# A change to a kernel

A Trainium2 kernel in raw Bass for eight cores. Each change is traced through the code before it is run; then its result is given, and at the end why.

## The inputs

The reference program's inputs, by name, type and shape, before any split over the cores:

~~~text
x: float32 [64, 64, 112, 112]
L0_conv_weight: float32 [64, 64]
L0_conv_bias: float32 [64]
L0_conv_offsets: int32 [64, 2]
L1_conv_weights: float32 [64, 8]
~~~

## The kernel

This version passes the check below. Lines that stand in the diff are not repeated here, as marked.

~~~python
from contextlib import ExitStack
import concourse.bass as bass
from concourse import mybir
import numpy as np
CORES = 8
P = 128
C = 64
BATCH, H, W = 64, 112, 112
IMAGES = BATCH // CORES
HALVES = P // C
IMAGE = C * H * W
SHARE = IMAGES * IMAGE
NORM_GROUPS = 32
MEMBERS = P // NORM_GROUPS
PAD = 3
HALO = -(-(PAD * W + PAD) // 64) * 64
BANK = 512
PAIRS = IMAGES // 2
PLANE = H * W
PIECE = 4 * W
PIECES = PLANE // PIECE
GROUP_PIECES = 2
GROUP = GROUP_PIECES * PIECE
GROUPS = PLANE // GROUP
CHUNK_GROUPS = 2
CHUNK = CHUNK_GROUPS * GROUP
CHUNK_PIECES = CHUNK // PIECE
# ... lines 28 to 48 stand in the diff
IDENTITY, SAME_GROUP, FIRST_TAP = 0, P, 2 * P
PARITY = FIRST_TAP + TAP_COLUMNS
ROW_LIMIT = PARITY + HALVES
SIGNS = ROW_LIMIT + HALVES
W0_ROW = SIGNS + MEMBERS - 1
# ... lines 54 to 60 stand in the diff
    x_pairs = x[HALO:HALO + SHARE].rearrange("(n p f) -> n p f", n=PAIRS, p=P)
    x_elements = x.rearrange("(n o) -> n o", o=1)
    out_pairs = out.rearrange("b c h w -> (b c h w)").rearrange("(n p f) -> n p f", n=PAIRS, p=P)
    channel_offsets = offsets.rearrange("(c h) d -> c h d", h=HALVES)[:, 0, :]
    channel_parameters = parameters.rearrange("(c h) d -> c h d", h=HALVES)[:, 0, :]
    with ExitStack() as ctx:
        def sb(name, shape, dt=f32):
            return ctx.enter_context(nc.sbuf_tensor(name, shape, dt))
        def sem(name):
            return ctx.enter_context(nc.semaphore(name))
        pairs = [sb(f"pairs{b}", [P, PLANE]) for b in range(PAIR_BUFS)]
        shifted = [sb(f"shifted{j}", [P, CHUNK]) for j in range(CHUNKS)]
        square_out = sb("square_out", [P, GROUP])
        params = sb("params", [P, PARAMETERS])
        identity = sb("identity", [P, C])
        group_mean = sb("group_mean", [P, C])
        group_share = sb("group_share", [P, C])
        w0_unmoved = sb("w0_unmoved", [P, C])
        w0_moved = sb("w0_moved", [P, C])
        w1_blocks = sb("w1_blocks", [P, C])
        w0_plain = sb("w0_plain", [P, 2, C])
        w0_swapped = sb("w0_swapped", [P, 2, C])
# ... lines 83 to 89 stand in the diff
        moments = sb("moments", [P, 3])
# ... lines 91 to 97 stand in the diff
        offs_f = sb("offs_f", [P, 2])
        flat_shift = sb("flat_shift", [P, 1])
        unmoved = sb("unmoved", [P, 1])
        to_other = sb("to_other", [P, 1])
        gather_shift = sb("gather_shift", [P, 1])
        start = sb("start", [P, CHUNKS], i32)
        index = sb("index", [P, PAIRS, CHUNKS], i32)
# ... lines 105 to 113 stand in the diff
        starts_ready, index_ready, shifted_cleared = sem("starts_ready"), sem("index_ready"), sem("shifted_cleared")
        x_loaded = [[sem(f"x_loaded{b}_{j}") for j in range(CHUNKS)] for b in range(PAIR_BUFS)]
        stored = [[sem(f"stored{b}_{j}") for j in range(CHUNKS)] for b in range(PAIR_BUFS)]
# ... lines 117 to 131 stand in the diff
            return n // PAIR_BUFS + 1
        def chunk_span(j):
            return slice(j * CHUNK, (j + 1) * CHUNK)
        def pieces_of(t, g):
# ... lines 136 to 143 stand in the diff
        chains.append(("x1", PAIRS - 1))
        def x_chain(n):
            return chains.index(("x", n))
# ... lines 147 to 198 stand in the diff
            for j in range(CHUNKS):
                nc.gpsimd.memset(shifted[j][:], 0.0).then_inc(shifted_cleared, 1)
            pool.wait_ge(matrices_ready, 1)
            for j in range(TAPS):
                nc.gpsimd.tensor_scalar(w1_diagonals[:, j, :], identity[:], column(W1_ROW + j), 1.0,
                                        ALU.mult, ALU.mult).then_inc(w1_spread, 1)
            pool.wait_ge(shifted_cleared, CHUNKS)
            for n in range(PAIRS):
                pool.wait_ge(index_ready, n + 1)
                pool.wait_ge(x_loaded[n % PAIR_BUFS][GATHER_AFTER], 16 * pair_uses(n))
                for j in range(CHUNKS):
                    if n > 0:
                        pool.wait_ge(l0_filled, (n - 1) * GROUPS + (j + 1) * CHUNK_GROUPS)
                    nc.gpsimd.indirect_dma_start(
                        shifted[j][:], None, x_elements,
                        bass.IndirectOffsetOnAxis(ap=index[:, n, j:j + 1], axis=0),
                        bounds_check=SHARE + 2 * HALO - 1, oob_is_err=False).then_inc(gathered[j], 16)
        @block.scalar
        def _(act):
            def square(n, g):
                t = n * GROUPS + g
                act.wait_ge(l0_added, t + 1)
                if t > 0:
                    act.wait_ge(squares_summed, t)
# ... lines 223 to 235 stand in the diff
            def x1_root(n):
                act.wait_ge(variance_ready, x1_chain(n) + 1)
# ... lines 238 to 272 stand in the diff
            def then(ins):
                nonlocal steps
                steps += 1
                ins.then_inc(dve_step, 1)
                dve.wait_ge(dve_step, steps)
            V = nc.vector
            V.memset(to_other[LOW, :], float(C * PLANE))
            V.memset(to_other[HIGH, :], -float(C * PLANE))
            dve.wait_ge(offsets_loaded, 32)
            then(V.tensor_copy(offs_f[:], offs[:]))
            then(V.scalar_tensor_tensor(flat_shift[:], offs_f[:, 0:1], float(W), offs_f[:, 1:2], ALU.mult, ALU.add))
            then(V.tensor_scalar(unmoved[:], flat_shift[:], 0.0, None, ALU.is_equal))
            then(V.scalar_tensor_tensor(gather_shift[:], unmoved[:], SKIPPED, flat_shift[:], ALU.mult, ALU.add))
            then(V.tensor_tensor(gather_shift[:], gather_shift[:], to_other[:], ALU.add))
            dve.wait_ge(starts_ready, 1)
            for n in range(PAIRS):
                V.tensor_scalar(index[:, n, :], start[:], gather_shift[:], float(n * HALVES * IMAGE),
                                ALU.add, ALU.add).then_inc(index_ready, 1)
            dve.wait_ge(params_loaded, 32)
            V.tensor_scalar(identity[:], params[:, IDENTITY:IDENTITY + P:HALVES], 1.0, None, ALU.mult)
            V.tensor_scalar(group_mean[:], params[:, SAME_GROUP:SAME_GROUP + P:HALVES], 1 / HALVES, None, ALU.mult)
            V.tensor_scalar(group_share[:], params[:, SAME_GROUP:SAME_GROUP + P:HALVES], 1 / (HALVES * PLANE), None,
                            ALU.mult).then_inc(matrices_ready, 1)
            for side in range(2):
                for k in range(PAD):
                    past, op = ((0.0, ALU.is_lt), (float(PAD - 1), ALU.is_gt))[side]
                    V.tensor_scalar(row_mask[:, side, k:k + 1], offs_f[:, 0:1], float(k), past, ALU.add, op)
                    V.tensor_scalar(col_mask[:, side, k:k + 1], offs_f[:, 1:2], float(k), past, ALU.add, op)
            w0_rows = params[:, W0_ROW:W0_ROW + C]
            then(V.tensor_scalar(w0_unmoved[:], w0_rows, unmoved[:], None, ALU.mult))
            then(V.tensor_tensor(w0_moved[:], w0_rows, w0_unmoved[:], ALU.subtract))
            def piece_stats(n, k):
                if k % CHUNK_PIECES == 0:
                    dve.wait_ge(x_loaded[n % PAIR_BUFS][k // CHUNK_PIECES], 16 * pair_uses(n))
                return V.bn_stats(bn[:, k, :], pair(n)[:, k * PIECE:(k + 1) * PIECE])
            def x_moments():
                then(V.bn_aggr(moments[:, 0:2], bn[:].rearrange("p k s -> p (k s)")))
                V.tensor_scalar(moments[:, 2:3], column(SIGNS), moments[:, 0:1], None, ALU.mult) \
                    .then_inc(moments_ready, 1)
            def next_pieces(n, first, end):
                for k in range(first, end):
                    ins = piece_stats(n, k)
                    if k == PIECES - 1:
                        then(ins)
                        x_moments()
# ... lines 318 to 325 stand in the diff
                then(V.tensor_tensor(x_small[:, 0, :], stats[:, :, 2], stats[:, :, 2], ALU.mult))
                V.scalar_tensor_tensor(x_small[:, 1, :], x_small[:, 0, :], EPS, stats[:, :, 1], ALU.add, ALU.add) \
                    .then_inc(variance_ready, 1)
            def x_weights(n):
                s = x_small
                dve.wait_ge(root_ready, x_chain(n) + 1)
                then(V.reciprocal(s[:, 0, :], s[:, 2, :]))
                then(V.tensor_tensor(s[:, 3, :], s[:, 0, :], s[:, 1, :], ALU.mult))
                then(V.scalar_tensor_tensor(s[:, 4, :], s[:, 3, :], -0.5, s[:, 0, :], ALU.mult, ALU.mult))
                then(V.scalar_tensor_tensor(s[:, 5, :], s[:, 4, :], 1.5, s[:, 0, :], ALU.add, ALU.mult))
                V.scalar_tensor_tensor(w0_plain[:, n % 2, :], w0_unmoved[:], s[:, 5, 0:1], identity[:],
                                       ALU.mult, ALU.add)
                V.tensor_scalar(w0_swapped[:, n % 2, :], w0_moved[:], s[:, 5, 1:2], None, ALU.mult) \
# ... lines 339 to 347 stand in the diff
                V.reduce_sum(x1_totals[:], x1_sums[:, n % 2, :, :], AX).then_inc(moments_ready, 1)
# ... lines 349 to 355 stand in the diff
                V.tensor_scalar(s[:, 1:2], s[:, 4:5], -1.0, EPS, ALU.mult, ALU.add).then_inc(variance_ready, 1)
            def x1_weights(n):
                s = x1_small
                dve.wait_ge(root_ready, x1_chain(n) + 1)
                then(V.reciprocal(s[:, 0:1], s[:, 2:3]))
                then(V.scalar_tensor_tensor(s[:, 3:4], s[:, 0:1], s[:, 1:2], s[:, 0:1], ALU.mult, ALU.mult))
                then(V.tensor_scalar(s[:, 4:5], s[:, 3:4], -0.5, 1.5, ALU.mult, ALU.add))
                then(V.tensor_tensor(s[:, 5:6], s[:, 0:1], s[:, 4:5], ALU.mult))
                V.scalar_tensor_tensor(w1_scaled[:, n % 2, :], w1_blocks[:], s[:, 5:6], identity[:],
# ... lines 365 to 372 stand in the diff
                for side, at in ((0, 0), (1, CHUNKS - 1)):
                    if j == at:
                        first = side * (CHUNK - PAD * W)
                        outer = shifted[j][:, first:first + PAD * W].rearrange("p (h w) -> p h w", w=W)
                        then(V.copy_predicated(outer, row_mask[:, side, :].unsqueeze(2).to_broadcast([P, PAD, W]),
                                               mean.to_broadcast([P, PAD, W])))
                columns = bass.AP(tensor=shifted[j], offset=0,
                                  ap=[[CHUNK, P], [W, CHUNK_ROWS], [W - PAD, 2], [1, PAD]])
                V.copy_predicated(
                    columns, col_mask[:].unsqueeze(1).to_broadcast([P, CHUNK_ROWS, 2, PAD]),
                    mean.unsqueeze(3).to_broadcast([P, CHUNK_ROWS, 2, PAD])).then_inc(edges_fixed, 1)
# ... lines 384 to 397 stand in the diff
            x_bias(0)
            edge(0, 1)
            for n in range(PAIRS):
# ... lines 401 to 410 stand in the diff
                    if n > 1:
                        if g == 0:
                            x1_moments(n - 1)
                        if g == 1:
                            x1_variance(n - 1)
                        if g == 2:
                            x1_weights(n - 1)
                        if g == 3:
                            x1_bias(n - 1)
# ... lines 420 to 428 stand in the diff
                    taken += STATS_BETWEEN[0]
                    x1_variance(0)
                    next_pieces(1, taken, taken + STATS_BETWEEN[1])
                    taken += STATS_BETWEEN[1]
                    dve.wait_ge(w1_taken, 1)
                    x1_weights(0)
                    x1_bias(0)
                    next_pieces(1, taken, PIECES)
                    x_variance(1)
                    edge(1, 0)
                    x_weights(1)
                    x_bias(1)
                    edge(1, 1)
            x1_moments(PAIRS - 1)
# ... lines 443 to 586 stand in the diff
    same_group = np.kron(np.eye(NORM_GROUPS), np.ones((MEMBERS, MEMBERS)))
    first_tap = (partition // HALVES * TAP_STRIDE * HALVES + half)[:, None]
    taps = (np.arange(TAP_COLUMNS)[None, :] - (TAPS - 1) * HALVES - first_tap) % P == 0
    parity = np.stack([half == 0, half == 1], axis=1)
    far = 4 * H
    limits = np.stack([np.where(half == 0, 0, -far), np.where(half == 1, PAD - 1, far)], axis=1)
    signs = np.array([[1, 1, -1, -1], [1, -1, 1, -1], [1, -1, -1, 1]])[:, member].T
    return np.concatenate([np.eye(P), same_group, taps, parity, limits, signs], axis=1).astype(np.float32)
def kernel(**inputs):
    import concourse.bacc as bacc
    from concourse.bass_utils import run_bass_kernel_spmd
    nc = bacc.Bacc("TRN2", target_bir_lowering=False, num_devices=CORES)
    w0, w1, b0, offsets = (np.repeat(np.asarray(inputs[name]), HALVES, axis=0) for name in
                           ("L0_conv_weight", "L1_conv_weights", "L0_conv_bias", "L0_conv_offsets"))
    shared = {"in_offsets": offsets,
              "in_parameters": np.concatenate([_constants(), w0, w1, b0[:, None]], axis=1)}
    x = np.ascontiguousarray(inputs["x"]).reshape(-1)
    around = np.zeros(HALO, x.dtype)
    x = np.concatenate([around, x, around])
    per_core = [{"in_x": x[c * SHARE:(c + 1) * SHARE + 2 * HALO], **shared}
                for c in range(CORES)]
    args = [nc.dram_tensor(name, a.shape, mybir.dt.from_np(a.dtype), kind="ExternalInput").ap()
            for name, a in per_core[0].items()]
    out = nc.dram_tensor("out", (IMAGES, C, H, W), mybir.dt.float32, kind="ExternalOutput").ap()
    build(nc, *args, out)
    results = run_bass_kernel_spmd(nc, per_core, core_ids=list(range(CORES))).results
    return np.concatenate([r["out"] for r in results])
~~~

## The check

Each version is built for the chip and then run in the instruction-level simulator with its race detector on. The run must end, and the outputs must be finite and agree with the reference within bounds. A version can fail by a data race, a semaphore race, a deadlock, NaN or inf, wrong values, a read of memory that it has not written, or a refusal by the build. The simulator fills memory that was never written with NaN and refuses most reads of bytes that still belong to an earlier tile.

## Change 1, to the kernel above

~~~diff
--- before.py
+++ after.py
@@ -28,21 +28,21 @@
 CHUNK_ROWS = CHUNK // W
 CHUNKS = PLANE // CHUNK
 PAIR_BUFS = 3
-SLOTS = 3
+L0_SLOTS, L1_BANKS = 2, 3
 LOW, HIGH = slice(0, C), slice(C, P)
-LAYER1_AFTER = [(0,) * 14, (1,) * 11 + (0,) * 3, (0,) * 3 + (1,) * 11, (1,) * 14]
-LAYER1_BETWEEN = 3
-STATS_AFTER = [(0, 0, 0, 0, 2, 2, 0, 0, 2, 2, 0, 0, 2, 2), (2, 2, 2, 2, 2, 2, 2, 2, 3, 3, 3, 3, 0, 0),
-               (2, 2, 2, 2, 2, 2, 2, 2, 3, 3, 3, 3, 0, 0), (0,) * 14]
+DUOS_AFTER = [(0,) * 7, (0, 1, 0, 1, 0, 1, 0), (1,) * 7, (1,) * 7]
+DUOS_BETWEEN = 2
+STATS_AFTER = [(0, 0, 0, 0, 2, 2, 0, 0, 2, 2, 0, 0, 2, 2), (2, 2, 2, 3, 3, 3, 3, 3, 3, 4, 0, 0, 0, 0),
+               (2, 2, 2, 3, 3, 3, 3, 3, 3, 4, 0, 0, 0, 0), (0,) * 14]
 STATS_BETWEEN = (4, 4)
 GATHER_AFTER = 4
 LOADS_AFTER = 3
-LAST_STATS_AFTER = 1
+STORES_AHEAD = 2
 EPS = 1e-5
 SKIPPED = float(1 << 25)
 assert PLANE % CHUNK == 0 and PIECE <= BANK and IMAGES * IMAGE + 2 * HALO < 1 << 24
 assert all(sum(pieces) == PIECES for pieces in STATS_AFTER[1:-1])
-assert sum(sum(counts) for counts in LAYER1_AFTER) + LAYER1_BETWEEN <= PAIRS * GROUPS
+assert CHUNK_GROUPS == 2 and sum(sum(duos) for duos in DUOS_AFTER) + DUOS_BETWEEN == (PAIRS - 1) * CHUNKS - 2
 TAPS = 8
 TAP_STRIDE = TAPS // 2
 TAP_COLUMNS = P + (TAPS - 1) * HALVES
@@ -54,7 +54,7 @@
 W1_ROW = W0_ROW + C
 BIAS = W1_ROW + TAPS
 PARAMETERS = BIAS + 1
-SWAPPED_MEAN, GROUP_BIAS, SWAPPED_STATS = 3, 4, 8
+PLAIN_STATS, SWAPPED_STATS, PLAIN_MEAN, SWAPPED_MEAN, GROUP_BIAS = 0, 4, 8, 9, 10
 def build(nc, x, offsets, parameters, out):
     f32, i32 = mybir.dt.float32, mybir.dt.int32
     ALU, ACT, AX = mybir.AluOpType, mybir.ActivationFunctionType, mybir.AxisListType.X
@@ -83,7 +83,7 @@
         w1_scaled = sb("w1_scaled", [P, 2, C])
         minus_bias0 = sb("minus_bias0", [P, 2, 1])
         bias_and_mean = sb("bias_and_mean", [P, 1])
-        bias1 = sb("bias1", [P, 2, 1])
+        bias1 = sb("bias1", [P, 2, 2])
         shift_guess = sb("shift_guess", [P, 2, 1])
         group_bias = sb("group_bias", [P, 1])
         bn = sb("bn", [P, PIECES, 6])
@@ -91,7 +91,7 @@
         x1_sums = sb("x1_sums", [P, 2, 2, GROUPS])
         x1_totals = sb("x1_totals", [P, 2])
         x_stats = sb("x_stats", [P, 2, 2, 3])
-        x1_stats = sb("x1_stats", [P, 2])
+        x1_stats = sb("x1_stats", [P, 3])
         x_small = sb("x_small", [P, 6, 2])
         x1_small = sb("x1_small", [P, 6])
         offs = sb("offs", [P, 2], i32)
@@ -105,9 +105,9 @@
         col_mask = sb("col_mask", [P, 2, PAD], i32)
         row_mask = sb("row_mask", [P, 2, PAD], i32)
         w1_diagonals = pairs[PAIR_BUFS - 1][:, 0:TAPS * C].rearrange("p (j c) -> p j c", j=TAPS)
-        slots = [ctx.enter_context(nc.psum_tensor(f"slot{s}", [P, GROUP_PIECES, BANK], f32)) for s in range(SLOTS)]
-        stats_ps = ctx.enter_context(nc.psum_tensor("stats_ps", [P, BANK], f32))
-        mean_ps = ctx.enter_context(nc.psum_tensor("mean_ps", [P, BANK], f32))
+        slots = [ctx.enter_context(nc.psum_tensor(f"slot{s}", [P, GROUP_PIECES, BANK], f32)) for s in range(L0_SLOTS)]
+        l1_banks = [ctx.enter_context(nc.psum_tensor(f"l1_bank{b}", [P, BANK], f32)) for b in range(L1_BANKS)]
+        small_ps = ctx.enter_context(nc.psum_tensor("small_ps", [P, BANK], f32))
         params_loaded, offsets_loaded = sem("params_loaded"), sem("offsets_loaded")
         matrices_ready, w1_spread, w1_placed = sem("matrices_ready"), sem("w1_spread"), sem("w1_placed")
         w1_taken = sem("w1_taken")
@@ -117,15 +117,17 @@
         gathered = [sem(f"gathered{j}") for j in range(CHUNKS)]
         edges_fixed = sem("edges_fixed")
         x_summed, l0_filled, l1_filled = sem("x_summed"), sem("l0_filled"), sem("l1_filled")
-        l0_added, l1_evacuated = sem("l0_added"), sem("l1_evacuated")
+        l0_added, l1_evacuated, l1_added = sem("l0_added"), sem("l1_evacuated"), sem("l1_added")
         squares_summed = sem("squares_summed")
-        moments_ready, stats_ready = sem("moments_ready"), sem("stats_ready")
+        moments_ready, plain_stats, stats_ready = sem("moments_ready"), sem("plain_stats"), sem("stats_ready")
+        plain_mean = sem("plain_mean")
         variance_ready, root_ready = sem("variance_ready"), sem("root_ready")
         weights_ready, mean_ready, bias_ready = sem("weights_ready"), sem("mean_ready"), sem("bias_ready")
         dve_step = sem("dve_step")
         def column(at):
             return params[:, at:at + 1]
         bias_in = column(BIAS)
+        STORE = 3 * 16
         def pair(n):
             return pairs[n % PAIR_BUFS]
         def pair_uses(n):
@@ -136,8 +138,8 @@
             return t[:, g * GROUP:(g + 1) * GROUP].rearrange("p (b c) -> p b c", b=GROUP_PIECES)
         def shifted_pieces(g):
             return pieces_of(shifted[g // CHUNK_GROUPS], g % CHUNK_GROUPS)
-        def products_in(slot):
-            return slots[slot][:, :, 0:PIECE]
+        def slot_of(t):
+            return slots[t % L0_SLOTS][:, :, 0:PIECE]
         chains = [("x", 0), ("x1", 0), ("x", 1)]
         for n in range(2, PAIRS):
             chains += [("x", n), ("x1", n - 1)]
@@ -147,52 +149,67 @@
         def x1_chain(n):
             return chains.index(("x1", n))
         TOTAL = PAIRS * GROUPS
-        following = {}
-        order, done = [], 0
-        for n in range(PAIRS):
-            for g in range(GROUPS):
-                count = LAYER1_AFTER[n][g]
-                following[n, g] = range(done, done + count)
-                order += [(0, n * GROUPS + g)] + [(1, t) for t in following[n, g]]
-                done += count
-            if n == 0:
-                between = range(LAYER1_BETWEEN)
-                order += [(1, t) for t in between]
-                done = LAYER1_BETWEEN
-        rest = range(done, TOTAL)
-        order += [(1, t) for t in rest]
-        place = {item: k for k, item in enumerate(order)}
-        def slot_of(layer, t):
-            return place[layer, t] % SLOTS
+        duo_after, first = {}, DUOS_BETWEEN
+        for n in range(1, PAIRS):
+            for i in range(CHUNKS):
+                if DUOS_AFTER[n][i]:
+                    duo_after[n, 2 * i] = first
+                    first += 1
+        between, leftover, last = range(DUOS_BETWEEN), range(first, TOTAL // 2 - CHUNKS), range(TOTAL // 2 - CHUNKS,
+                                                                                                TOTAL // 2)
+        piece_order = []
+        for d in range(TOTAL // 2):
+            steps = ((0, 0), (0, 1), (1, 0), (1, 1)) if d in duo_after.values() else ((0, 0), (1, 0), (0, 1), (1, 1))
+            piece_order += [(2 * d + side, k) for side, k in steps]
+        place = {piece: q for q, piece in enumerate(piece_order)}
+        def taken_by_vector(t):
+            return t >= TOTAL - GROUPS and t % 2 == 1
+        def evacuations(q):
+            by_vector = sum(taken_by_vector(t) for t, k in piece_order[:q])
+            return q - by_vector, by_vector
+        def bank_of(t, k):
+            return l1_banks[place[t, k] % L1_BANKS][:, 0:PIECE]
+        def piece_of(n, g, k):
+            return pieces_of(pair(n), g)[:, k, :]
         block = ctx.enter_context(nc.Block())
         @block.sync
         def _(sp):
             def load(n, j):
                 if n >= PAIR_BUFS:
-                    sp.wait_ge(stored[n % PAIR_BUFS][j], 16 * pair_uses(n - PAIR_BUFS))
+                    sp.wait_ge(stored[n % PAIR_BUFS][j], STORE * pair_uses(n - PAIR_BUFS))
                 elif n == PAIR_BUFS - 1 and j == 0:
                     sp.wait_ge(w1_placed, 1)
                 sp.dma_start(pair(n)[:, chunk_span(j)], x_pairs[n, :, chunk_span(j)]) \
                     .then_inc(x_loaded[n % PAIR_BUFS][j], 16)
             def store(n, j):
-                sp.wait_ge(l1_evacuated, n * GROUPS + (j + 1) * CHUNK_GROUPS)
-                sp.dma_start(out_pairs[n, :, chunk_span(j)], pair(n)[:, chunk_span(j)]) \
-                    .then_inc(stored[n % PAIR_BUFS][j], 16)
+                by_scalar, by_vector = evacuations(2 * GROUP_PIECES * (n * CHUNKS + j + 1))
+                sp.wait_ge(l1_evacuated, by_scalar)
+                if by_vector:
+                    sp.wait_ge(l1_added, by_vector)
+                plain, swapped = (slice(g * GROUP, (g + 1) * GROUP) for g in (2 * j, 2 * j + 1))
+                done = stored[n % PAIR_BUFS][j]
+                sp.dma_start(out_pairs[n, :, plain], pair(n)[:, plain]).then_inc(done, 16)
+                sp.dma_start(out_pairs[n, LOW, swapped], pair(n)[HIGH, swapped]).then_inc(done, 16)
+                sp.dma_start(out_pairs[n, HIGH, swapped], pair(n)[LOW, swapped]).then_inc(done, 16)
+            for rows in (LOW, HIGH):
+                sp.dma_start(params[rows, :], channel_parameters).then_inc(params_loaded, 16)
             for n in range(PAIR_BUFS):
                 if n == 1:
                     sp.wait_ge(gathered[LOADS_AFTER], 16)
                 for j in range(CHUNKS):
                     load(n, j)
             for n in range(PAIR_BUFS, PAIRS):
-                for j in range(CHUNKS):
-                    store(n - PAIR_BUFS, j)
-                    load(n, j)
+                for j in range(CHUNKS + STORES_AHEAD):
+                    if j < CHUNKS:
+                        store(n - PAIR_BUFS, j)
+                    if j >= STORES_AHEAD:
+                        load(n, j - STORES_AHEAD)
             for n in range(PAIRS - PAIR_BUFS, PAIRS):
                 for j in range(CHUNKS):
                     store(n, j)
             for b in range(PAIR_BUFS):
                 for j in range(CHUNKS):
-                    sp.wait_ge(stored[b][j], 16 * len(range(b, PAIRS, PAIR_BUFS)))
+                    sp.wait_ge(stored[b][j], STORE * len(range(b, PAIRS, PAIR_BUFS)))
         @block.gpsimd
         def _(pool):
             nc.gpsimd.iota(start[:], [[CHUNK, CHUNKS]], base=HALO, channel_multiplier=PLANE).then_inc(starts_ready, 1)
@@ -223,13 +240,17 @@
                 nc.scalar.activation(pieces_of(square_out, 0), pieces_of(pair(n), g), ACT.Square,
                                      bias=shift_guess[:, n % 2, :],
                                      accum_out=x1_sums[:, n % 2, 1, g:g + 1]).then_inc(squares_summed, 1)
-            def layer1(t):
+            def layer1(t, k):
                 n, g = divmod(t, GROUPS)
-                if g == 0:
+                if g == 0 and k == 0:
                     act.wait_ge(bias_ready, x1_chain(n) + 1)
-                act.wait_ge(l1_filled, t + 1)
-                nc.scalar.activation(pieces_of(pair(n), g), products_in(slot_of(1, t)), ACT.Identity,
-                                     bias=bias1[:, n % 2, :]).then_inc(l1_evacuated, 1)
+                act.wait_ge(l1_filled, place[t, k] + 1)
+                nc.scalar.activation(piece_of(n, g, k), bank_of(t, k), ACT.Identity,
+                                     bias=bias1[:, n % 2, t % 2:t % 2 + 1]).then_inc(l1_evacuated, 1)
+            def duo(d):
+                for t, k in piece_order[4 * d:4 * d + 4]:
+                    if not taken_by_vector(t):
+                        layer1(t, k)
             def x_root(n):
                 act.wait_ge(variance_ready, x_chain(n) + 1)
                 nc.scalar.activation(x_small[:, 2, :], x_small[:, 1, :], ACT.Sqrt).then_inc(root_ready, 1)
@@ -238,35 +259,36 @@
                 nc.scalar.activation(x1_small[:, 2:3], x1_small[:, 1:2], ACT.Sqrt).then_inc(root_ready, 1)
             for rows in (LOW, HIGH):
                 act.dma_start(offs[rows, :], channel_offsets).then_inc(offsets_loaded, 16)
-            for rows in (LOW, HIGH):
-                act.dma_start(params[rows, :], channel_parameters).then_inc(params_loaded, 16)
             act.wait_ge(w1_placed, 1)
-            nc.scalar.activation(w1_blocks[:], mean_ps[:, 0:C], ACT.Identity).then_inc(w1_taken, 1)
+            nc.scalar.activation(w1_blocks[:], slots[0][:, 0, 0:C], ACT.Identity).then_inc(w1_taken, 1)
             x_root(0)
             for n in range(PAIRS):
                 for g in range(GROUPS):
-                    if g == 2 and n > 1:
-                        x1_root(n - 1)
-                    if g == GROUPS - 1 and 0 < n < PAIRS - 1:
-                        x_root(n + 1)
                     if g > 0:
                         square(n, g - 1)
                     elif n > 1:
                         square(n - 1, GROUPS - 1)
-                    for t in following[n, g]:
-                        layer1(t)
+                    if g == 2 and n > 1:
+                        x1_root(n - 1)
+                    if g == 11 and 0 < n < PAIRS - 1:
+                        x_root(n + 1)
+                    at, side = g - g % 2, g % 2
+                    if (n, at) in duo_after:
+                        for k in range(GROUP_PIECES):
+                            layer1(2 * duo_after[n, at] + side, k)
                 if n == 0:
                     square(0, GROUPS - 1)
                     x1_root(0)
-                    for t in between:
-                        if t == LAYER1_BETWEEN - 1:
-                            x_root(1)
-                        layer1(t)
+                    for d in between:
+                        duo(d)
+                    x_root(1)
             square(PAIRS - 1, GROUPS - 1)
-            for t in rest:
-                if t == TOTAL - GROUPS:
+            for d in leftover:
+                if d == leftover[-1]:
                     x1_root(PAIRS - 1)
-                layer1(t)
+                duo(d)
+            for d in last:
+                duo(d)
         @block.vector
         def _(dve):
             steps = 0
@@ -318,8 +340,8 @@
             def x_variance(n):
                 stats = x_stats[:, n % 2, :, :]
                 dve.wait_ge(stats_ready, x_chain(n) + 1)
-                V.tensor_copy(stats[:, 0, :], stats_ps[:, 0:3])
-                then(V.tensor_copy(stats[:, 1, :], mean_ps[:, SWAPPED_STATS:SWAPPED_STATS + 3]))
+                V.tensor_copy(stats[:, 0, :], small_ps[:, PLAIN_STATS:PLAIN_STATS + 3])
+                then(V.tensor_copy(stats[:, 1, :], small_ps[:, SWAPPED_STATS:SWAPPED_STATS + 3]))
                 V.scalar_tensor_tensor(shift_guess[:, n % 2, :], stats[:, 0, 0:1], -1.0, group_bias[:],
                                        ALU.mult, ALU.subtract)
                 V.tensor_tensor(bias_and_mean[:], bias_in, stats[:, 0, 0:1], ALU.add)
@@ -339,9 +361,8 @@
                     .then_inc(weights_ready, 1)
             def x_bias(n):
                 dve.wait_ge(mean_ready, x_chain(n) + 1)
-                V.scalar_tensor_tensor(minus_bias0[:, n % 2, :], mean_ps[:, 0:1],
-                                       stats_ps[:, SWAPPED_MEAN:SWAPPED_MEAN + 1], bias_and_mean[:],
-                                       ALU.add, ALU.subtract).then_inc(bias_ready, 1)
+                V.tensor_tensor(minus_bias0[:, n % 2, :], small_ps[:, PLAIN_MEAN:PLAIN_MEAN + 1], bias_and_mean[:],
+                                ALU.subtract).then_inc(bias_ready, 1)
                 dve.wait_ge(bias_ready, x_chain(n) + 1)
             def x1_moments(n):
                 dve.wait_ge(squares_summed, (n + 1) * GROUPS)
@@ -349,7 +370,8 @@
             def x1_variance(n):
                 s = x1_small
                 dve.wait_ge(stats_ready, x1_chain(n) + 1)
-                then(V.tensor_copy(x1_stats[:], stats_ps[:, 0:2]))
+                V.tensor_copy(x1_stats[:, 2:3], small_ps[:, SWAPPED_STATS:SWAPPED_STATS + 1])
+                then(V.tensor_copy(x1_stats[:, 0:2], small_ps[:, PLAIN_STATS:PLAIN_STATS + 2]))
                 then(V.tensor_tensor(s[:, 0:1], x1_stats[:, 0:1], shift_guess[:, n % 2, :], ALU.add))
                 then(V.scalar_tensor_tensor(s[:, 4:5], s[:, 0:1], s[:, 0:1], x1_stats[:, 1:2],
                                             ALU.mult, ALU.subtract))
@@ -365,8 +387,10 @@
                                        ALU.mult, ALU.add).then_inc(weights_ready, 1)
             def x1_bias(n):
                 dve.wait_ge(mean_ready, x1_chain(n) + 1)
-                V.tensor_tensor(bias1[:, n % 2, :], x1_stats[:, 0:1], mean_ps[:, 0:1], ALU.subtract) \
-                    .then_inc(bias_ready, 1)
+                V.tensor_tensor(bias1[:, n % 2, 0:1], x1_stats[:, 0:1], small_ps[:, PLAIN_MEAN:PLAIN_MEAN + 1],
+                                ALU.subtract)
+                V.tensor_tensor(bias1[:, n % 2, 1:2], x1_stats[:, 2:3], small_ps[:, SWAPPED_MEAN:SWAPPED_MEAN + 1],
+                                ALU.subtract).then_inc(bias_ready, 1)
             def edge(n, j):
                 dve.wait_ge(gathered[j], 16 * (n + 1))
                 mean = x_stats[:, n % 2, 1, 0:1].unsqueeze(2)
@@ -384,14 +408,19 @@
             def layer0(n, g):
                 t = n * GROUPS + g
                 dve.wait_ge(l0_filled, t + 1)
-                V.tensor_scalar(pieces_of(pair(n), g), products_in(slot_of(0, t)), minus_bias0[:, n % 2, :], None,
+                V.tensor_scalar(pieces_of(pair(n), g), slot_of(t), minus_bias0[:, n % 2, :], None,
                                 ALU.subtract, ALU.add, accum_out=x1_sums[:, n % 2, 0, g:g + 1]).then_inc(l0_added, 1)
+            def layer1(t, k):
+                n, g = divmod(t, GROUPS)
+                dve.wait_ge(l1_filled, place[t, k] + 1)
+                V.tensor_scalar(piece_of(n, g, k), bank_of(t, k), bias1[:, n % 2, 1:2], None,
+                                ALU.add).then_inc(l1_added, 1)
             for k in range(PIECES):
                 ins = piece_stats(0, k)
             then(ins)
             x_moments()
             dve.wait_ge(stats_ready, 1)
-            then(V.tensor_copy(group_bias[:], stats_ps[:, GROUP_BIAS:GROUP_BIAS + 1]))
+            then(V.tensor_copy(group_bias[:], small_ps[:, GROUP_BIAS:GROUP_BIAS + 1]))
             x_variance(0)
             x_weights(0)
             edge(0, 0)
@@ -401,10 +430,6 @@
                 has_next = n + 1 < PAIRS
                 taken = 0
                 for g in range(GROUPS):
-                    if g == GROUPS - 1 and n > 0 and has_next:
-                        x_variance(n + 1)
-                        edge(n + 1, 0)
-                        x_weights(n + 1)
                     layer0(n, g)
                     if g % CHUNK_GROUPS == 0 and 2 <= g // CHUNK_GROUPS + 2 < CHUNKS:
                         edge(n, g // CHUNK_GROUPS + 2)
@@ -420,9 +445,16 @@
                     if has_next:
                         next_pieces(n + 1, taken, taken + STATS_AFTER[n][g])
                         taken += STATS_AFTER[n][g]
-                        if g == GROUPS - 1 and n > 0:
-                            x_bias(n + 1)
-                            edge(n + 1, 1)
+                        if n > 0:
+                            if g == 10:
+                                x_variance(n + 1)
+                            if g == 11:
+                                x_weights(n + 1)
+                                edge(n + 1, 0)
+                            if g == 12:
+                                x_bias(n + 1)
+                            if g == GROUPS - 1:
+                                edge(n + 1, 1)
                 if n == 0:
                     x1_moments(0)
                     next_pieces(1, taken, taken + STATS_BETWEEN[0])
@@ -443,144 +475,170 @@
             x1_variance(PAIRS - 1)
             x1_weights(PAIRS - 1)
             x1_bias(PAIRS - 1)
+            for t, k in piece_order:
+                if taken_by_vector(t):
+                    layer1(t, k)
         @block.tensor
         def _(pe):
-            waiting = None
-            def slot_free(layer, t):
-                before = place[layer, t] - SLOTS
-                if before >= 0:
-                    used_by, number = order[before]
-                    pe.wait_ge(l1_evacuated if used_by else l0_added, number + 1)
+            beside = None
             def from_shifted(t, k):
                 n, g = divmod(t, GROUPS)
                 if k == 0:
                     if g % CHUNK_GROUPS == 0:
                         pe.wait_ge(edges_fixed, n * CHUNKS + g // CHUNK_GROUPS + 1)
                     pe.wait_ge(x_summed, t + 1)
-                into, weight = products_in(slot_of(0, t))[:, k, :], w0_swapped[:, n % 2, :]
+                into, weight = slot_of(t)[:, k, :], w0_swapped[:, n % 2, :]
                 piece = shifted_pieces(g)[:, k, :]
                 nc.tensor.matmul(into[HIGH, :], weight[LOW, :], piece[LOW, :], start=False, stop=True)
                 ins = nc.tensor.matmul(into[LOW, :], weight[HIGH, :], piece[HIGH, :], start=False, stop=True)
                 if k == GROUP_PIECES - 1:
                     ins.then_inc(l0_filled, 1)
+            def layer1(t, k):
+                n, g = divmod(t, GROUPS)
+                if g == 0 and k == 0:
+                    pe.wait_ge(weights_ready, x1_chain(n) + 1)
+                if place[t, k] >= L1_BANKS:
+                    by_scalar, by_vector = evacuations(place[t, k] - L1_BANKS + 1)
+                    pe.wait_ge(l1_evacuated, by_scalar)
+                    if by_vector:
+                        pe.wait_ge(l1_added, by_vector)
+                into, weight, piece = bank_of(t, k), w1_scaled[:, n % 2, :], piece_of(n, g, k)
+                to_low, to_high = (LOW, HIGH) if t % 2 == 0 else (HIGH, LOW)
+                nc.tensor.matmul(into[to_low, :], weight[LOW, :], piece[LOW, :], start=True, stop=True)
+                nc.tensor.matmul(into[to_high, :], weight[HIGH, :], piece[HIGH, :], start=True, stop=True) \
+                    .then_inc(l1_filled, 1)
+            def in_swapped_tiles(k):
+                if beside is not None:
+                    work, t = beside
+                    work(t, k)
             def layer0(n, g):
-                nonlocal waiting
+                nonlocal beside
                 t = n * GROUPS + g
                 if g == 0:
                     pe.wait_ge(weights_ready, x_chain(n) + 1)
-                slot_free(0, t)
+                if t >= L0_SLOTS:
+                    pe.wait_ge(l0_added, t - L0_SLOTS + 1)
                 weight = w0_plain[:, n % 2, :]
                 for k in range(GROUP_PIECES):
-                    into, piece = products_in(slot_of(0, t))[:, k, :], pieces_of(pair(n), g)[:, k, :]
+                    into, piece = slot_of(t)[:, k, :], piece_of(n, g, k)
                     nc.tensor.matmul(into[LOW, :], weight[LOW, :], piece[LOW, :], start=True, stop=False)
                     ins = nc.tensor.matmul(into[HIGH, :], weight[HIGH, :], piece[HIGH, :], start=True, stop=False)
                     if k == GROUP_PIECES - 1:
                         ins.then_inc(x_summed, 1)
-                    if waiting is not None:
-                        from_shifted(waiting, k)
-                waiting = t
-            def layer1(t):
-                nonlocal waiting
-                n, g = divmod(t, GROUPS)
-                if g == 0:
-                    pe.wait_ge(weights_ready, x1_chain(n) + 1)
-                slot_free(1, t)
-                weight = w1_scaled[:, n % 2, :]
+                    in_swapped_tiles(k)
+                beside = from_shifted, t
+            def duo_behind(d):
+                nonlocal beside
                 for k in range(GROUP_PIECES):
-                    into, piece = products_in(slot_of(1, t))[:, k, :], pieces_of(pair(n), g)[:, k, :]
-                    nc.tensor.matmul(into[LOW, :], weight[LOW, :], piece[LOW, :], start=True, stop=True)
-                    ins = nc.tensor.matmul(into[HIGH, :], weight[HIGH, :], piece[HIGH, :], start=True, stop=True)
-                    if k == GROUP_PIECES - 1:
-                        ins.then_inc(l1_filled, 1)
-                    if waiting is not None:
-                        from_shifted(waiting, k)
-                waiting = None
+                    layer1(2 * d, k)
+                    in_swapped_tiles(k)
+                beside = layer1, 2 * d + 1
+            def duo(d):
+                for t, k in piece_order[4 * d:4 * d + 4]:
+                    layer1(t, k)
             def finish_layer0():
-                nonlocal waiting
-                if waiting is not None:
-                    for k in range(GROUP_PIECES):
-                        from_shifted(waiting, k)
-                waiting = None
+                nonlocal beside
+                for k in range(GROUP_PIECES):
+                    in_swapped_tiles(k)
+                beside = None
             def x_group_stats(n):
                 number = x_chain(n)
                 pe.wait_ge(moments_ready, number + 1)
                 if number > 0:
                     pe.wait_ge(bias_ready, number)
-                else:
-                    pe.wait_ge(w1_taken, 1)
-                swapped = mean_ps[:, SWAPPED_STATS:SWAPPED_STATS + 3]
+                for rows in (LOW, HIGH):
+                    ins = nc.tensor.matmul(small_ps[rows, PLAIN_STATS:PLAIN_STATS + 3], group_mean[rows, :],
+                                           moments[rows, :], start=True, stop=True)
+                ins.then_inc(plain_stats, 1)
+                pe.wait_ge(plain_stats, number + 1)
                 for rows, others in ((LOW, HIGH), (HIGH, LOW)):
-                    nc.tensor.matmul(stats_ps[rows, 0:3], group_mean[rows, :], moments[rows, :], start=True, stop=True)
-                    ins = nc.tensor.matmul(swapped[others, :], group_mean[rows, :], moments[rows, :],
-                                           start=True, stop=True)
+                    ins = nc.tensor.matmul(small_ps[others, SWAPPED_STATS:SWAPPED_STATS + 3], group_mean[rows, :],
+                                           moments[rows, :], start=True, stop=True)
                 ins.then_inc(stats_ready, 1)
             def x1_group_stats(n):
                 number = x1_chain(n)
                 pe.wait_ge(moments_ready, number + 1)
                 pe.wait_ge(bias_ready, number)
                 for rows in (LOW, HIGH):
-                    ins = nc.tensor.matmul(stats_ps[rows, 0:2], group_share[rows, :], x1_totals[rows, :],
-                                           start=True, stop=True)
+                    ins = nc.tensor.matmul(small_ps[rows, PLAIN_STATS:PLAIN_STATS + 2], group_share[rows, :],
+                                           x1_totals[rows, :], start=True, stop=True)
+                ins.then_inc(plain_stats, 1)
+                pe.wait_ge(plain_stats, number + 1)
+                for rows, others in ((LOW, HIGH), (HIGH, LOW)):
+                    ins = nc.tensor.matmul(small_ps[others, SWAPPED_STATS:SWAPPED_STATS + 1], group_share[rows, :],
+                                           x1_totals[rows, 0:1], start=True, stop=True)
                 ins.then_inc(stats_ready, 1)
             def x_mean_product(n):
-                pe.wait_ge(weights_ready, x_chain(n) + 1)
+                number = x_chain(n)
+                pe.wait_ge(weights_ready, number + 1)
                 mean = x_stats[:, n % 2, :, 0]
+                at = slice(PLAIN_MEAN, PLAIN_MEAN + 1)
+                for rows in (LOW, HIGH):
+                    ins = nc.tensor.matmul(small_ps[rows, at], w0_plain[rows, n % 2, :], mean[rows, 0:1],
+                                           start=True, stop=False)
+                ins.then_inc(plain_mean, 1)
+                pe.wait_ge(plain_mean, number + 1)
                 for rows, others in ((LOW, HIGH), (HIGH, LOW)):
-                    nc.tensor.matmul(mean_ps[rows, 0:1], w0_plain[rows, n % 2, :], mean[rows, 0:1],
-                                     start=True, stop=True)
-                    ins = nc.tensor.matmul(stats_ps[others, SWAPPED_MEAN:SWAPPED_MEAN + 1],
-                                           w0_swapped[rows, n % 2, :], mean[rows, 1:2], start=True, stop=True)
+                    ins = nc.tensor.matmul(small_ps[others, at], w0_swapped[rows, n % 2, :], mean[rows, 1:2],
+                                           start=False, stop=True)
                 ins.then_inc(mean_ready, 1)
             def x1_mean_product(n):
-                pe.wait_ge(weights_ready, x1_chain(n) + 1)
+                number = x1_chain(n)
+                pe.wait_ge(weights_ready, number + 1)
                 for rows in (LOW, HIGH):
-                    ins = nc.tensor.matmul(mean_ps[rows, 0:1], w1_scaled[rows, n % 2, :], x1_stats[rows, 0:1],
-                                           start=True, stop=True)
+                    ins = nc.tensor.matmul(small_ps[rows, PLAIN_MEAN:PLAIN_MEAN + 1], w1_scaled[rows, n % 2, :],
+                                           x1_stats[rows, 0:1], start=True, stop=True)
+                ins.then_inc(plain_mean, 1)
+                pe.wait_ge(plain_mean, number + 1)
+                for rows, others in ((LOW, HIGH), (HIGH, LOW)):
+                    ins = nc.tensor.matmul(small_ps[others, SWAPPED_MEAN:SWAPPED_MEAN + 1], w1_scaled[rows, n % 2, :],
+                                           x1_stats[rows, 0:1], start=True, stop=True)
                 ins.then_inc(mean_ready, 1)
             pe.wait_ge(matrices_ready, 1)
             pe.wait_ge(params_loaded, 32)
             for rows in (LOW, HIGH):
-                nc.tensor.matmul(stats_ps[rows, GROUP_BIAS:GROUP_BIAS + 1], group_mean[rows, :], bias_in[rows, :],
+                nc.tensor.matmul(small_ps[rows, GROUP_BIAS:GROUP_BIAS + 1], group_mean[rows, :], bias_in[rows, :],
                                  start=True, stop=True)
             pe.wait_ge(w1_spread, TAPS)
             for j in range(TAPS):
                 at = FIRST_TAP + (TAPS - 1 - j) * HALVES
                 for rows in (LOW, HIGH):
-                    ins = nc.tensor.matmul(mean_ps[rows, 0:C], params[rows, at:at + P:HALVES], w1_diagonals[rows, j, :],
+                    ins = nc.tensor.matmul(slots[0][rows, 0, 0:C], params[rows, at:at + P:HALVES], w1_diagonals[rows, j, :],
                                            start=j == 0, stop=j == TAPS - 1)
             ins.then_inc(w1_placed, 1)
             x_group_stats(0)
             x_mean_product(0)
+            pe.wait_ge(w1_taken, 1)
             for n in range(PAIRS):
                 for g in range(GROUPS):
                     layer0(n, g)
                     if n > 1:
-                        if g == 1:
+                        if g == 2:
                             x1_group_stats(n - 1)
-                        if g == 3:
+                        if g == 4:
                             x1_mean_product(n - 1)
-                    for t in following[n, g]:
-                        layer1(t)
-                    if g == GROUPS - 1:
-                        finish_layer0()
-                    if 0 < n < PAIRS - 1 and g == GROUPS - 1:
-                        x_mean_product(n + 1)
-                    if 0 < n < PAIRS - 1 and g == GROUPS - 2:
-                        x_group_stats(n + 1)
+                    if 0 < n < PAIRS - 1:
+                        if g == 11:
+                            x_group_stats(n + 1)
+                        if g == GROUPS - 1:
+                            x_mean_product(n + 1)
+                    if (n, g) in duo_after:
+                        duo_behind(duo_after[n, g])
+                finish_layer0()
                 if n == 0:
                     x1_group_stats(0)
                     x1_mean_product(0)
-                    for t in between:
-                        layer1(t)
-                        if t == LAYER1_BETWEEN - 2:
-                            x_group_stats(1)
+                    for d in between:
+                        duo(d)
+                    x_group_stats(1)
                     x_mean_product(1)
-            for t in rest:
-                layer1(t)
-                if t == rest[0] + LAST_STATS_AFTER:
+            for d in leftover:
+                duo(d)
+                if d == leftover[0]:
                     x1_group_stats(PAIRS - 1)
-                if t == TOTAL - GROUPS:
-                    x1_mean_product(PAIRS - 1)
+            x1_mean_product(PAIRS - 1)
+            for d in last:
+                duo(d)
 def _constants():
     partition = np.arange(P)
     half, member = partition % HALVES, partition % MEMBERS
~~~

### Trace

**Step 1. Hunks, in order.**
- Constants: `L0_SLOTS, L1_BANKS = 2, 3`. `DUOS_AFTER` is new, `STATS_AFTER` has new values in its middle rows, and `STORES_AHEAD = 2`.
- `small_ps` columns: stats 0..2 and 4..6, means 8 and 9, group bias 10.
- Tiles: `bias1` becomes [P,2,2] and `x1_stats` [P,3].
- PSUM: two 2-bank slots, three `l1_banks`, one `small_ps`.
- Semaphores: `l1_added`, `plain_stats`, `plain_mean`; `STORE = 48`.
- Order tables: `duo_after`, `piece_order`, `evacuations`, `taken_by_vector`.
- Sync queue: three DMAs per store, parameter loads moved here, loads trail stores by two.
- ScalarE: per-piece layer 1, roots moved, `w1_blocks` read from `slots[0]`.
- VectorE: statistics read from `small_ps`, chains moved to g = 10..13, a new `layer1` loop at the end.
- TensorE: odd groups use swapped tiles; plain and swapped matmuls are separated by semaphores.

**Step 2. Sizes and tables.** PLANE = 12544, PIECE = 448, PIECES = 28, GROUPS = 14, CHUNKS = 7, TOTAL = 56. The duo sum is 0+3+7+7+2 = 19, and 3·7−2 = 19, so the assert holds. `STATS_AFTER[1]` gives 6+18+4 = 28. PSUM takes 4+3+1 = 8 banks, which fits exactly. Duos 2, 3, 4 fall at n=1, g=2, 6, 10; 5..11 in n=2; 12..18 in n=3; leftover is 19, 20; last is 21..27.

**Step 3. Row tiles in one bank.** Can `small_ps` receive matmuls from two row tiles on one quadrant at once? Plain rows LOW write LOW, while the swapped ones write LOW from HIGH. Between them stands `pe.wait_ge(plain_stats, number + 1)`, on an increment attached to the last plain matmul, and matmuls complete in order. The mean product starts after `weights_ready`, which VectorE reaches only past `stats_ready`. The next chain waits `bias_ready`. The Trainium skill's PSUM page asks for exactly this ordering between different row tiles; it is present.

**Step 4. Accumulation bits.** `x_mean_product` writes column 8 plain with `start=True`, then swapped with `start=False`. Nothing writes the bank between the two, so the second adds. Data in column 10 survives, since a start clears bits and not data. In the slots, `pe.wait_ge(x_summed, t + 1)` orders plain before swapped, and the two pieces lie in separate banks.

**Step 5. `slots[0]` for w1.** It is written by eight tap matmuls and read by ScalarE after `w1_placed`. Layer 0 at t=0 would overwrite it, but `pe.wait_ge(w1_taken, 1)` stands before the loop.

**Step 6. Layer 1 banks.** First trip: places 0, 1, 2 need no wait. Place 3 waits on `evacuations(1)` = (1, 0). Middle: duo 4 has places 16..19 in order (8,0),(8,1),(9,0),(9,1). Place 19 needs the evacuation of place 16, which ScalarE does at g=10 before its `x_root` at g=11, so nothing circular arises. Last: place 111 waits on `evacuations(109)`, split between both readers. Bank reuse is guarded.

**Step 7. Deadlock over the moved chains.** At n=1, g=10 VectorE waits `stats_ready`; TensorE issues it after `layer0(1, 11)`, which needs `l0_added` only for group 9. At g=12 VectorE waits `mean_ready`; TensorE's `layer0(1, 13)` needs group 11, already added. For pair 3, piece 16 at n=2, g=6 needs `load(3, 4)`, issued after `store(0, 6)`, which needs duo 6. Duo 6's odd half runs inside `layer0(2, 3)`. No cycle.

**Step 8. Stores.** Three DMAs add 48, and the wait is for the full 48 per use, so no partial count is trusted. The final wait for buffer 0 is 96. The swapped DMAs undo the partition exchange of the odd groups; their bias is column 1 of `bias1`, formed from the swapped statistics. Values agree.

**Step 9. Reuse of `bias1` against ScalarE.** Does `x1_bias(3)` overwrite slot 1 while ScalarE still uses it for pair 1? Duo 13 ends at n=3, g=3, and `x1_root(3)` comes later on the same queue. VectorE waits `root_ready` before `x1_weights(3)`, so this direction closes.

**Step 10. The new VectorE reader of `bias1`.** The last writer is in `x1_bias(3)`: `V.tensor_tensor(bias1[:, n % 2, 1:2], ...).then_inc(bias_ready, 1)`. The function ends there with no wait, unlike `x_bias`, which ends in `dve.wait_ge(bias_ready, x_chain(n) + 1)`. The next VectorE instruction is `layer1(43, 0)`, with `bias1[:, n % 2, 1:2]` as its per-partition scalar: the very bytes just written.

Its only wait is `dve.wait_ge(l1_filled, place[t, k] + 1)`. Duo 21 has order (42,0),(43,0),(42,1),(43,1), so `place[43, 0]` = 85 and the wait is for 86. Does that imply the bias write has completed?

TensorE's fill of place 85 waits `weights_ready` ≥ 8 at (42,0), then `evacuations(83)` = (83, 0). Those 83 pieces belong to pairs 0 to 2. ScalarE's first wait for `bias_ready` ≥ 8 is in `layer1(42, 0)`, place 84, which is not among them. TensorE itself does not wait on `bias_ready` after chain 7. So `l1_filled` can reach 86 straight after `x1_mean_product(3)`, independently of the bias write.

The Trainium skill's VectorE page states that the pipeline drain does not make a same-engine read after write safe, and that a [P,1] value used as the next instruction's scalar operand is read stale without a semaphore. This is that case, with no instruction in between.

**Step 11. Could later waits cover it?** Place 87, the next vector piece, needs `evacuations(85)`, which includes place 84 and hence `bias_ready` 8. Only the first vector read, (43, 0), is therefore unordered, and it occurs on every run.

**Step 12. Remaining places.** `shift_guess` written at g=10 is last read by squares that `x1_moments` has already waited for. `w0_plain` reuse is ordered by `l0_filled`. Parameter loads on the sync queue keep their wait of 32. Each new VectorE instruction has one PSUM tensor input.

**Step 13. Weighing.** One fault stands: the read of `bias1[:, 1, 1:2]` by VectorE's `layer1(43, 0)` is not ordered with VectorE's own write just before. The missing order is present on every schedule, so the race detector is expected to report it; stale values would be its consequence. The forecast is a data race in SBUF.

Verdict before the run: it fails with a data race (chance of passing: 5 in 100).

### Result

The version failed with a data race.

~~~text
RaceCondition: Single-core race (core 0)
READ(bias1) without proper synchronization with prior op WRITE(bias1) which is DVE instruction #345, but this READ is only synchronized with DVE instructions through #343.
Prior Instruction I-1324 : DVE TensorTensor out=[dt.float32@bias1_set+3:[[4, 128], [1, 1]]] in=[dt.float32@x1_stats_set+2:[[3, 128], [1, 1]], dt.float32@small_ps_set+9:[[512, 128], [1, 1]]] op=AluOpType.subtract  update:S[bias_ready]++1
Current Instruction I-1326 : DVE TensorScalarPtr wait:S[l1_filled]>=86 out=[dt.float32@pairs0_set+896:[[12544, 128], [1, 448]]] in=[dt.float32@l1_bank1_set:[[512, 128], [1, 448]], dt.float32@bias1_set+3:[[4, 128], [1, 1]]] op0=AluOpType.add reverse0=False op1=AluOpType.bypass reverse1=False apply_transpose=False is_tensor_scalar_addr=False is_scalar_tensor_tensor=False is_tensor_tensor_scan=False negate_second_output=False  update:S[l1_added]++1
~~~

## Trying a fix

Step 10 already found this fault. The message's WRITE, DVE instruction #345 (I-1324), is the second subtract of `x1_bias(3)`; its READ, I-1326, is `layer1(43, 0)` with `l1_filled` >= 86. A repair must make VectorE wait for `bias_ready` at the chain's count before that read.

~~~diff
--- before.py
+++ after.py
@@ -392,4 +392,5 @@
                 V.tensor_tensor(bias1[:, n % 2, 1:2], x1_stats[:, 2:3], small_ps[:, SWAPPED_MEAN:SWAPPED_MEAN + 1],
                                 ALU.subtract).then_inc(bias_ready, 1)
+                dve.wait_ge(bias_ready, x1_chain(n) + 1)
             def edge(n, j):
                 dve.wait_ge(gathered[j], 16 * (n + 1))
~~~

The new wait is for `bias_ready` >= 8 in the last chain, reached only by the increment of the write itself, so `layer1(43, 0)` reads completed bytes. Every chain increments `bias_ready` once, on VectorE, so the wait needs no other engine and adds no deadlock. What remains is a fault that the first report hid, in the last duos, the bank reuse or the split stores; the trace found those waits sound. Chance of passing: 85 in 100.

The patched version passed the check.

The run confirms that the wait added to `x1_bias` cures the fault, in the simulator and not on a chip. Only the call for the last pair needs it: in the three earlier calls it adds order, and VectorE gives up running ahead of its own write. "A repair must make VectorE wait" is too strong: a TensorE wait for `bias_ready` 8 before place 85 would also order the read, through `l1_filled`.

## Why change 1 failed

The rule is from the VectorE page of the Trainium skill: the drain does not make a same-engine read after write safe, and a [P,1] scalar operand was measured stale without a semaphore. So the hazard is real on a chip; whether the wait on `l1_filled` lasts long enough there is not run. Before the change only ScalarE read `bias1`, behind `act.wait_ge(bias_ready, x1_chain(n) + 1)`.

The trace in hindsight. The forecast was right. Step 10 decided it, and step 11 correctly narrows the unordered vector reads to the first.

Step 5 has a false count: "written by eight tap matmuls"; the loop over `TAPS` runs `for rows in (LOW, HIGH)` inside, so there are 16. The `w1_taken` conclusion is unaffected. Step 12 names the wrong last reader of `shift_guess`: after the squares, `x1_variance` of the same pair reads it on VectorE, and its `then` waits for that read before the later `x_variance` writes the slot, so that conclusion holds too. Step 13 writes "The missing order is present on every schedule"; by steps 10 and 11 the order is absent on every schedule.

The patched version adds only a wait on VectorE, so under the check's inputs its pass supports the trace's conclusions about deadlock, banks, stores and values in the simulator; it settles nothing about the chip.

To carry over. When work moves to the engine that also produces its scalar operand, check that the completion of the producer's write is ordered before the first read, most simply by a wait on the producer's own increment: the semaphore for another operand, here `l1_filled`, may not include it, and VectorE program order does not replace it.
